# A change to a kernel

A Trainium2 kernel in raw Bass. Each change is traced through the code before it is run; then its result is given, and at the end why.

## The inputs

The reference program's inputs, by name, type and shape:

~~~text
L0_attn_x: float32 [4, 2048, 512]
L0_attn_W_kv_down: float32 [512, 128]
L0_attn_W_k_up: float32 [128, 512]
L0_attn_W_v_up: float32 [128, 512]
L0_attn_W_q: float32 [512, 512]
L0_attn_W_q_rope: float32 [512, 32]
L0_attn_W_k_rope: float32 [128, 32]
L0_attn_W_o: float32 [512, 512]
L0_ffn_W_r: float32 [512, 512]
L0_ffn_W_k: float32 [512, 512]
L0_ffn_W_v: float32 [512, 512]
L0_ffn_mu_r: float32 [512]
L0_ffn_mu_k: float32 [512]
L0_c: float32 [4, 512]
L0_wmod: float32 [512, 3072]
~~~

## The kernel

This version passes the check below. Parts that the changes do not touch are left out, as marked.

~~~python
from contextlib import ExitStack
import concourse.bass as bass
from concourse import mybir
F32 = mybir.dt.float32
F32R = mybir.dt.float32r
ALU = mybir.AluOpType
ACT = mybir.ActivationFunctionType
AX_X = mybir.AxisListType.X
P = 128
NB, T, D = 4, 2048, 512
NH, HD, DR = 16, 32, 32
DC = 128
CH = 512
NCH = NB * T // CH
TCH = T // CH
NC = D // P
TB = CH // P
GH = P // HD
NG = NH // GH
NU = NG * NB
# ... lines 21 to 23 left out
def as_f32(ap):
    return ap.bitcast(F32)
def waits(eng, *pairs):
    pairs = [(sem, v if isinstance(v, int) else eng.snap(v)) for sem, v in pairs]
    for sem, v in pairs:
        eng.wait_ge(sem, v)
def wait_alone(eng, sem, value, mark):
    eng.wait_ge(sem, value)
    eng.sem_inc(mark, 1)
def three_pass(mm, out, stat, mov, first=True, last=True):
    mm(out, stat[0], mov[0], start=first, stop=False)
    mm(out, stat[1], mov[0], start=False, stop=False)
    return mm(out, stat[0], mov[1], start=False, stop=last)
def setup(nc, keep, dram, scratch, prj):
    with ExitStack() as ctx:
        sb = lambda n, s, d: ctx.enter_context(nc.sbuf_tensor("mod_" + n, s, d))
        sem = lambda n: ctx.enter_context(nc.semaphore("mod_" + n))
# ... lines 41 to 45 left out
        graw, gabs, gate = (sb(n, [NB, 2, D], F32) for n in ("graw", "gabs", "gate"))
        ps_col = ctx.enter_context(nc.psum_tensor("mod_ps_col", [P, 4, NC, NB], F32))
        ps_row = ctx.enter_context(nc.psum_tensor("mod_ps_row", [NB, 6, D], F32))
        c_in, w_in = sem("c_in"), [sem(f"w_in{part}") for part in range(6)]
# ... lines 50 to 52 left out
        w_hi, w_lo = sem("w_hi"), sem("w_lo")
# ... lines 54 to 73 left out
        def _(pool):
            pool.memset(keep["ident_f"][:], 0.0).then_inc(fill, 1)
            pool.memset(keep["mask_qk"][:], 0.0).then_inc(fill, 1)
# ... lines 77 to 82 left out
        def _(dve):
# ... lines 84 to 97 left out
            for i, part in enumerate(COLUMN_PARTS):
                dve.wait_ge(row_ready, i + 1)
                dve.tensor_copy(rows[:, i, :], ps_row[:, part, :]).then_inc(rows_ready, 1)
# ... lines 101 to 113 left out
            for i, (raw, (hi, lo)) in enumerate(prj["weights"]):
                dve.wait_ge(w_hi, i + 1)
                dve.tensor_tensor(lo[:], raw[:], as_f32(hi[:]), ALU.subtract).then_inc(w_lo, 1)
        @block.tensor
        def _(pe):
            pe.wait_ge(s_ready, 1)
            for part in COLUMN_PARTS + GATE_PARTS:
                pe.wait_ge(w_in[part], 16)
                for c in range(NC):
                    mm = pe.matmul(ps_row[:, part, :], s_t[:, c, :], wmod[:, c, part * D:(part + 1) * D],
                                   start=(c == 0), stop=(c == NC - 1))
                mm.then_inc(row_ready, 1)
            pe.wait_ge(filled, 2)
            for i in range(4):
                pe.wait_ge(rows_ready, i + 1)
                for c in range(NC):
                    mm = pe.transpose(ps_col[:, i, c, :], rows[:, i, c * P:(c + 1) * P], keep["ident_f"][0:NB, 0:NB])
                mm.then_inc(col_ready, 1)
# ... lines 132 to 135 left out
def load_projection(sp, dram, prj):
    w_in, x_v = prj["w_in"], dram["x"].rearrange("b (t m p) d -> (b t) p m d", m=TB, p=P)
    sp.dma_start(prj["x_sb"][:], x_v[0]).then_inc(prj["x_in"], 16)
    (draw, _), (qrraw, _), (wraw, _), (krraw, _), (upraw, _) = prj["weights"]
    sp.dma_start(draw[:], dram["w_down"].rearrange("(c p) n -> p c n", p=P)).then_inc(w_in, 16)
    qr = dram["w_qr"].rearrange("(c p) n -> p c n", p=P)
    sp.dma_start(qrraw[:, :, 0:DR], qr).then_inc(w_in, 16)
    sp.dma_start(qrraw[:, :, DR:DR + DR // 2], qr[:, :, DR // 2:]).then_inc(w_in, 16)
    sp.dma_start(qrraw[:, :, DR + DR // 2:], qr[:, :, 0:DR // 2]).then_inc(w_in, 16)
    sp.dma_start(wraw[:], dram["w_q"].rearrange("(c p) n -> p c n", p=P)).then_inc(w_in, 16)
    sp.dma_start(krraw[:, 0:DR], dram["w_kr"]).then_inc(w_in, 16)
    sp.dma_start(krraw[:, DR:DR + DR // 2], dram["w_kr"][:, DR // 2:]).then_inc(w_in, 16)
    sp.dma_start(krraw[:, DR + DR // 2:], dram["w_kr"][:, 0:DR // 2]).then_inc(w_in, 16)
    sp.dma_start(upraw[:, 0, :], dram["w_kup"]).then_inc(w_in, 16)
    sp.dma_start(upraw[:, 1, :], dram["w_vup"]).then_inc(w_in, 16)
    sp.dma_start(prj["rot_tab"][:], dram["rope"][0]).then_inc(prj["tab_in"], 16)
def projection_buffers(nc, ctx):
    sb = lambda n, s, d: ctx.enter_context(nc.sbuf_tensor("prj_" + n, s, d))
    pair = lambda n, s: (sb(n + "_hi", s, F32R), sb(n + "_lo", s, F32R))
# ... lines 155 to 158 left out
    for n in ("w_in", "x_in", "tab_in"):
        prj[n] = ctx.enter_context(nc.semaphore("prj_" + n))
    return prj
def projection(nc, keep, dram, scratch, prj, ops):
    with ExitStack() as ctx:
        sb = lambda n, s, d: ctx.enter_context(nc.sbuf_tensor("prj_" + n, s, d))
        sem = lambda n: ctx.enter_context(nc.semaphore("prj_" + n))
        pair = lambda n, s: (sb(n + "_hi", s, F32R), sb(n + "_lo", s, F32R))
        w_down, w_qr, w_q, w_kr, w_up = (w for raw, w in prj["weights"])
        x_sb, rot_tab, x_in, tab_in = (prj[n] for n in ("x_sb", "rot_tab", "x_in", "tab_in"))
# ... lines 169 to 181 left out
        ps_t = ctx.enter_context(nc.psum_tensor("prj_ps_t", [P, NC, CH], F32))
        ps = ctx.enter_context(nc.psum_tensor("prj_ps_proj", [P, 4, CH], F32))
# ... lines 184 to 192 left out
        IDX = {g: i for i, g in enumerate(GRP)}
# ... lines 194 to 203 left out
        sp_mark, dve_mark = sem("sp_mark"), sem("dve_mark")
        block = ctx.enter_context(nc.Block())
        @block.sync
        def _(sp):
            x_v = dram["x"].rearrange("b (t m p) d -> (b t) p m d", m=TB, p=P)
            sp.wait_ge(xn_ready, TB)
            sp.dma_start(x_sb[:], x_v[1]).then_inc(x_in, 16)
# ... lines 211 to 213 left out
            def body(n, load_x, load_tab):
                if load_x:
                    wait_alone(sp, xn_ready, TB * (n + 1) + TB, sp_mark)
                    sp.dma_start(x_sb[:], x_v[n + 2]).then_inc(x_in, 16)
                wait_alone(sp, hi_ready, len(HI) * n + HI["q3"], sp_mark)
                sp.dma_start(to["q_hi"][n], as_f32(q[0][:])).then_inc(st_q, 16)
                wait_alone(sp, *was_taken("q3", n), sp_mark)
                wait_alone(sp, *was_taken("q2", n), sp_mark)
                wait_alone(sp, *was_taken("q1", n), sp_mark)
                wait_alone(sp, *was_taken("q0", n), sp_mark)
                sp.dma_start(to["q_lo"][n], as_f32(q[1][:])).then_inc(st_q, 16)
                wait_alone(sp, rot_hi, 2 * n + 2, sp_mark)
                if load_tab:
                    sp.dma_start(rot_tab[:], dram["rope"][n + 1]).then_inc(tab_in, 16)
                for j in range(2):
                    sp.dma_start(to_r[0][j][n], as_f32(rot[0][:, j, :])).then_inc(st_r, 16)
                wait_alone(sp, rot_lo, 2 * n + 2, sp_mark)
                for j in range(2):
                    sp.dma_start(to_r[1][j][n], as_f32(rot[1][:, j, :])).then_inc(st_r, 16)
                wait_alone(sp, hi_ready, len(HI) * n + HI["k3"], sp_mark)
                sp.dma_start(to["k_hi"][n], as_f32(k[0][:])).then_inc(st_k, 16)
                for g in ("k3", "k2", "k1", "k0"):
                    wait_alone(sp, *was_taken(g, n), sp_mark)
                sp.dma_start(to["k_lo"][n], as_f32(k[1][:])).then_inc(st_k, 16)
                for g in ("v0", "v1", "v2", "v3"):
                    wait_alone(sp, *was_taken(g, n), sp_mark)
# ... lines 240 to 251 left out
        def _(dve):
            for t in taken:
                dve.sem_inc(t, 1)
            def layernorm(n):
                dve.wait_ge(x_in, 16 * n + 16)
                for m in range(TB):
                    dve.bn_stats(stats[:, m, :], x_sb[:, m, :]).then_inc(bn_done, 1)
# ... lines 259 to 263 left out
            def normalise(n, reuse):
# ... lines 265 to 267 left out
                for m in range(TB):
                    dve.tensor_scalar(xn[:, m, :], x_sb[:, m, :], mv[:, m, 0:1], rstd[:, m:m + 1],
                                      ALU.subtract, ALU.mult).then_inc(xn_ready, 1)
            def modulate(n, reuse):
                for c in range(NC):
# ... lines 273 to 275 left out
                    dve.tensor_scalar(h_f[:, c, :], ps_t[:, c, :], keep["mod"][:, 1, c, bass.ds(n, 1)],
                                      keep["mod"][:, 0, c, bass.ds(n, 1)], ALU.mult, ALU.add).then_inc(hf_ready, 1)
# ... lines 278 to 289 left out
            def low_part(g, dst, hi, n, store, per):
# ... lines 291 to 294 left out
                dve.tensor_tensor(dst, ps[:, b, :], as_f32(hi), ALU.subtract).then_inc(taken[b], 1)
# ... lines 296 to 323 left out
        def _(act):
            for s in (st_q, st_k, st_v, st_r):
                act.sem_inc(s, 1)
            def split_h(n, c, reuse):
# ... lines 328 to 330 left out
                act.copy(h[0][:, c, :], h_f[:, c, :]).then_inc(hhi_ready, 1)
            def high_part(g, dst, n, store, per):
# ... lines 333 to 335 left out
                act.copy(dst, ps[:, IDX[g] % 4, :]).then_inc(hi_ready, 1)
            def take_v(m, n):
# ... lines 338 to 340 left out
                act.copy(v_sb[:, :, m, :], ps[:, b, :].rearrange("p (g c) -> p g c", g=NG)).then_inc(taken[b], 1)
            def rotary_high(j, n):
                act.wait_ge(rot_sum, 2 * n + j + 1)
                act.wait_ge(st_r, 64 * n + 1)
                act.copy(rot[0][:, j, :], rot_f[:, j, :]).then_inc(rot_hi, 1)
# ... lines 346 to 370 left out
        def _(pool):
            def inv_std(n):
                pool.wait_ge(veps_done, n + 1)
                pool.tensor_tensor(rstd[:], veps[:], keep["minus_half"][:], ALU.pow).then_inc(rstd_done, 1)
            def low_h(n):
                for c in range(NC):
                    pool.wait_ge(hhi_ready, NC * n + c + 1)
                    pool.tensor_tensor(h[1][:, c, :], h_f[:, c, :], as_f32(h[0][:, c, :]), ALU.subtract).then_inc(hlo_ready, 1)
            def low_rotary(j, n):
                pool.wait_ge(rot_hi, 2 * n + j + 1)
                pool.tensor_tensor(rot[1][:, j, :], rot_f[:, j, :], as_f32(rot[0][:, j, :]), ALU.subtract).then_inc(rot_lo, 1)
# ... lines 382 to 394 left out
        def _(pe):
            mm = pe.matmul
            def transposes(n, reuse):
# ... lines 398 to 400 left out
                for c in range(NC):
                    for m in range(TB):
                        last = pe.transpose(ps_t[:, c, m * P:(m + 1) * P], xn[:, m, c * P:(c + 1) * P], keep["ident_f"][:])
                    last.then_inc(t_ready, 1)
            def over_channels(g, w, lo_col, width, n):
                pe.wait_ge(*bank_free(g, n))
                for c in range(NC):
                    if IDX[g] == 0:
                        pe.wait_ge(hlo_ready, NC * n + c + 1)
                    last = three_pass(mm, ps[0:width, IDX[g] % 4, :],
                                      [a[:, c, lo_col:lo_col + width] for a in w], [a[:, c, :] for a in h],
                                      first=(c == 0), last=(c == NC - 1))
                last.then_inc(grp_ready, 1)
            def from_latent(g, stat, mov, width, n):
                pe.wait_ge(*bank_free(g, n))
                three_pass(mm, ps[0:width, IDX[g] % 4, :], stat, mov).then_inc(grp_ready, 1)
# ... lines 417 to 439 left out
STEPS = [TB * (j + 1) for j in range(TCH)]
FIRST = [sum(STEPS[:j]) for j in range(TCH)]
NSTEP = sum(STEPS)
RING = 5
# ... lines 444 to 446 left out
SHARE_OF = ("TTTT", "GGGGTGGG", "GGGTGGGGTGGG", "GGGTGGGTGGGGTGGG")
# ... lines 448 to 457 left out
def max_pieces(j):
    return [(j, hh, r, kc) for kc in range(j + 1) for hh in range(GH) for r in range(TB)]
def room(s):
    if s == NSTEP:
        return CH // 2
    return step_width(s) * (2 if any(s - FIRST[j] in (2, 3) for j in range(1, TCH)) else 5) // 5
def maximum_plan():
    plan = {t: [] for t in range(NU * NSTEP)}
    early = lambda it: it[-1] == 0
    spans = []
    for u in range(NU):
# ... lines 469 to 471 left out
        else:
            spans += [(u - 1, mine[0] + [it for it in mine[2] if early(it)] + mine[1], range(23, NSTEP + 1)),
                      (u, [it for it in mine[2] if not early(it)] + mine[3], range(2, 22))]
    for u, items, steps in spans:
        seen, done = 0, 0
        for s in steps:
            seen += room(s)
            upto = len(items) * seen // sum(map(room, steps))
            plan[NSTEP * u + s] += items[done:upto]
            done = upto
    for t in range(NU * NSTEP - 1, -1, -1):
        for it in plan[t]:
            if it[2] != "turn" and it[1:] == max_pieces(it[1])[-1]:
                plan[t + 1].append((*it[:2], "turn"))
    return plan
def operands(nc, ctx):
    sb = lambda n, s, d: ctx.enter_context(nc.sbuf_tensor("att_" + n, s, d))
# ... lines 489 to 496 stand in the diff
        return scratch[a][i % NCH][:, None, :].broadcast_to([DR, GH, CH])
    def load_q_a(u, j):
        i = TCH * u + j
        for row, src in ((0, heads["q_hi"][i]), (HD, rotary("qr_hi", i)),
                         (2 * HD, heads["q_hi"][i]), (3 * HD, rotary("qr_hi", i))):
            sp.dma_start(as_f32(ops["q_a"][j][row:row + HD, :, :]), src).then_inc(ops["q_in"][j], 16)
    def load_q_b(u, j):
        i = TCH * u + j
        for row, src in ((0, heads["q_lo"][i]), (HD, rotary("qr_lo", i))):
            sp.dma_start(as_f32(ops["q_b"][j][row:row + HD, :, :]), src).then_inc(ops["qb_in"][j], 16)
    def load_k_a(u, j):
        i = TCH * u + j
        for row, src in ((0, heads["k_hi"][i]), (HD, rotary("kr_hi", i)),
                         (2 * HD, heads["k_lo"][i]), (3 * HD, rotary("kr_lo", i))):
            sp.dma_start(as_f32(ops["k_a"][row:row + HD, :, j * CH:(j + 1) * CH]), src).then_inc(ops["k_in"][j], 16)
    def load_k_b(u, j):
        i = TCH * u + j
        for row, src in ((0, heads["k_hi"][i]), (HD, rotary("kr_hi", i))):
            sp.dma_start(as_f32(k_b[row:row + HD, :, j * CH:(j + 1) * CH]), src).then_inc(kb_in[j], 16)
# ... lines 516 to 532 stand in the diff
        neg_max = sb("neg_max", [GH * TB, TCH, P], F32R)
        rden, *o_sb = (sb(n, [P, CH], F32) for n in ("rden", "o_sb0", "o_sb1"))
        ps_s = [ctx.enter_context(nc.psum_tensor(f"att_ps_s{i}", [P, CH], F32)) for i in range(SBANKS)]
        ps_o = ctx.enter_context(nc.psum_tensor("att_ps_o", [P, CH], F32))
        ps_d = ctx.enter_context(nc.psum_tensor("att_ps_d", [P, CH], F32))
        ps_m = ctx.enter_context(nc.psum_tensor("att_ps_m", [P, MBANKS, CH], F32))
        q_in, k_in, qb_in, v_in = (ops[n] for n in ("q_in", "k_in", "qb_in", "v_in"))
        kb_in = [sem(f"kb_in{j}") for j in range(TCH)]
        m_in = [sem(f"m_in{j}") for j in range(TCH)]
        scores_ready = sem("scores_ready")
# ... lines 543 to 550 left out
        o_stored = sem("o_stored")
# ... lines 552 to 563 left out
        assert NSTEP % RING == 0
# ... lines 565 to 571 left out
        CLOSED = [j for j in range(TCH) if set(SHARE_OF[j]) != {"T"}]
        def denominators_ready(u, j):
            if j not in CLOSED:
                return pv_done, NSTEP * u + FIRST[j] + STEPS[j] + RING
            return den_ready, len(CLOSED) * u + CLOSED.index(j) + 2
        STEP_OF = [(u, j, i) for u in range(NU) for j in range(TCH) for i in range(STEPS[j])]
        CLOSE_AT = {NSTEP * u + FIRST[j] + STEPS[j] - 1 + LAG: (u, j) for u in range(NU) for j in range(TCH)}
# ... lines 579 to 583 left out
        sp_mark, pool_mark = sem("sp_mark"), sem("pool_mark")
        block = ctx.enter_context(nc.Block())
        @block.sync
        def _(sp):
            load_q_a, load_q_b, load_k_a, load_k_b, load_v, (heads, rotary) = operand_loads(sp, scratch, ops, k_b, kb_in)
# ... lines 589 to 591 left out
            def load_k_next(u):
                i = TCH * u
                for row, src in ((0, heads["k_hi"][i]), (HD, rotary("kr_hi", i)),
                                 (2 * HD, heads["k_lo"][i]), (3 * HD, rotary("kr_lo", i))):
                    sp.dma_start(as_f32(k_next[row:row + HD, :, :]), src).then_inc(kn_in, 16)
            def place_max(u, j):
                wait_alone(sp, piece_taken, turned(u, j), sp_mark)
                sp.dma_start(as_f32(q_b[j][2 * HD:2 * HD + 1, :, :]).rearrange("o h (r t) -> o (h r) t", t=P),
                             as_f32(neg_max[:, j, :])).then_inc(m_in[j], 16)
# ... lines 601 to 606 stand in the diff
                if nxt:
# ... lines 608 to 623 stand in the diff
                        wait_alone(sp, scores_ready, GH * (NSTEP * u + FIRST[TCH - 1] + TB * (c + 1)), sp_mark)
                        load_k_a(u + 1, c)
                        load_k_b(u + 1, c)
                        wait_alone(sp, pv_done, NSTEP * u + FIRST[TCH - 1] + TB * (c + 1) + RING, sp_mark)
                        load_v(u + 1, c)
                        if c == 1:
                            place_max(u + 1, 0)
                    wait_alone(sp, scores_ready, GH * (NSTEP * u + NSTEP), sp_mark)
# ... lines 632 to 635 left out
                    wait_alone(sp, pv_done, NSTEP * (u + 1) + RING, sp_mark)
# ... lines 637 to 640 left out
            wait_alone(sp, m_in[0], 16, sp_mark)
# ... lines 642 to 644 left out
            for u in range(NU):
                body(u, u + 1 < NU)
            store_o(NU - 1, TCH - 1)
            sp.wait_ge(o_stored, 16 * NU * TCH)
        @block.scalar
        def _(act):
            act.sem_inc(probs_ready, SBANKS)
            def place_first_max(j):
                act.wait_ge(piece_taken, turned(0, j))
                act.dma_start(as_f32(q_b[j][2 * HD:2 * HD + 1, :, :]).rearrange("o h (r t) -> o (h r) t", t=P),
                              as_f32(neg_max[:, j, :])).then_inc(m_in[j], 16)
            act.sem_inc(o_copied, 1)
            def exponentials(t):
                u, j, i = STEP_OF[t]
                c0 = max(0, i - TB * j) * P
                for hh in range(GH):
                    act.wait_ge(scores_ready, GH * t + hh + 1)
# ... lines 662 to 667 left out
            def take_output(u, j):
                act.wait_ge(pv_done, NSTEP * u + FIRST[j] + STEPS[j] + RING)
                if TCH * u + j >= 2:
                    act.wait_ge(o_stored, 16 * (TCH * u + j - 1))
                act.copy(o_sb[j % 2][:], ps_o[:]).then_inc(o_copied, 1)
# ... lines 673 to 681 left out
        def _(dve):
# ... lines 683 to 685 left out
            def maxima(items):
                for item in items:
# ... lines 688 to 693 left out
                    _, _, hh, r, kc = item
# ... lines 695 to 729 left out
        def _(pool):
            pool.sem_inc(sum_added, len(SHARES))
            pool.sem_inc(den_ready, 1)
            pool.memset(as_f32(k_b[2 * HD:2 * HD + 1, :, :]), 1.0).then_inc(ones_ready, 1)
# ... lines 734 to 738 left out
            def body(u):
                for j in range(TCH):
                    for i in range(STEPS[j]):
                        s = FIRST[j] + i
                        c0 = CH - step_width(s)
                        new = probs[s % RING][:, :, c0:CH]
                        steps = shares.get((j, i), ())
                        if i < TB * j and steps:
                            pool.wait_ge(probs_ready, heads_ready(u, s, GH - 1))
                        if i >= TB * j:
                            wait_alone(pool, probs_ready, heads_ready(u, s, GH - 1), pool_mark)
# ... lines 750 to 752 left out
                        if len(steps) == 2:
                            pool.wait_ge(den_ready, len(CLOSED) * u + CLOSED.index(j) + 1)
                            pool.tensor_tensor(sum_g[:], probs[(FIRST[j] + steps[0]) % RING][:], new, ALU.add).then_inc(sum_added, 1)
                        elif steps:
                            pool.wait_ge(sum_added, summed(u, j, i) - 1)
                            pool.tensor_tensor(sum_g[:, :, c0:CH], sum_g[:, :, c0:CH], new, ALU.add).then_inc(sum_added, 1)
# ... lines 759 to 761 left out
        def _(pe):
            mm = pe.matmul
# ... lines 764 to 766 left out
            def maximum(item):
# ... lines 768 to 772 left out
                if item[2] == "turn":
                    pe.wait_ge(max_ready, LAST.index((u, *max_pieces(j)[-1])) + 1)
                    pe.transpose(ps_m[0:GH * TB, bank, 0:P], row_max[:, j, :], keep["ident_f"][:]).then_inc(piece_ready, 1)
                    return
                _, _, hh, r, kc = item
                if hh == 0 and r == 0:
# ... lines 779 to 785 left out
                keys = k_next[:, hh, 0:width] if from_next(item) else k_a[:, hh, kc * CH:kc * CH + width]
                mm(ps_m[:, bank, 0:width], q_a[j][:, hh, r * P:(r + 1) * P], keys, start=True, stop=True).then_inc(piece_ready, 1)
            def scores(u, j, i, hh):
                s = FIRST[j] + i
                at = GH * (NSTEP * u + s) + hh
                bank = at % SBANKS
                c0 = max(0, i - TB * j) * P
                need = [(probs_ready, at + 1)]
                if i == 0 and hh == 0:
                    need += [(qb_in[j], 2 * 16 * (u + 1)), (m_in[j], 16 * u + 16)]
                if i == TB * j and hh == 0:
                    need += [(k_in[j], loads(u)), (kb_in[j], 2 * 16 * (u + 1))]
# ... lines 798 to 804 stand in the diff
                    last = mm(out[hh * HD:(hh + 1) * HD, c0:CH], stat(hh), mov[:, hh, c0:CH],
                              start=start, stop=stop, skip_group_check=True)
                return last
            ones = lambda hh: keep["ones32"][:]
            def weighted_values(u, j, i):
                s = FIRST[j] + i
                c0 = max(0, i - TB * j) * P
                if i >= TB * j:
                    pe.wait_ge(cleared, future_cleared(u, j, i))
                else:
                    pe.wait_ge(probs_ready, heads_ready(u, s, GH - 1))
# ... lines 816 to 819 left out
                last = over_keys(ps_o, lambda hh: v[:, i // TB, i % TB, hh * HD:(hh + 1) * HD], probs[s % RING],
                                 start=(i == 0), stop=(i == STEPS[j] - 1), c0=c0)
                if SHARE_OF[j][i] == "T":
                    first = i == SHARE_OF[j].index("T")
                    if first:
                        pe.wait_ge(den_taken, TCH * u + j + 1)
                    last = over_keys(ps_d, ones, probs[s % RING], start=first,
                                     stop=(j not in CLOSED and i == STEPS[j] - 1), c0=c0)
                last.then_inc(pv_done, 1)
            def close_denominators(u, j):
                if "T" not in SHARE_OF[j]:
                    pe.wait_ge(den_taken, TCH * u + j + 1)
                pe.wait_ge(sum_added, summed(u, j, SHARE_OF[j].rindex("G")))
                last = over_keys(ps_d, ones, sum_g, start=("T" not in SHARE_OF[j]), stop=True)
                last.then_inc(den_ready, 1)
# ... lines 835 to 837 left out
            for t in range(NU * NSTEP + LAG):
                parts = [lambda hh=hh: scores(*STEP_OF[t], hh) for hh in range(GH) if t < NU * NSTEP]
                if t > LAG and t % 2 == 1:
                    parts.append(lambda: [weighted_values(*STEP_OF[due]) for due in (t - LAG - 1, t - LAG)])
                items = PLAN.get(t, [])
                for n, part in enumerate(parts):
                    part()
                    for it in items[len(items) * n // len(parts):len(items) * (n + 1) // len(parts)]:
# ... lines 846 to 862 stand in the diff
        mv = sb("mv", [P, TB, 2], F32)
        veps = sb("veps", [P, TB], F32)
        rstd = sb("rstd", [P, TB], F32)
# ... lines 866 to 883 stand in the diff
        x1_ready, x1_copied = sem("x1_ready"), sem("x1_copied")
        bn_done, mv_done, veps_done, rstd_done = sem("bn_done"), sem("mv_done"), sem("veps_done"), sem("rstd_done")
        xn_ready, t_ready, h2_ready, carry_ready = sem("xn_ready"), sem("t_ready"), sem("h2_ready"), sem("carry_ready")
        diff_ready = sem("diff_ready")
        mix_ready, mix_hi, mix_lo = ([sem(f"{a}_{g}") for g in "rk"] for a in ("mix_ready", "mix_hi", "mix_lo"))
# ... lines 889 to 891 left out
        IDX = {g: i for i, g in enumerate(GRP)}
# ... lines 893 to 903 left out
            return (taken[m], 1) if isinstance(n, int) and n == 0 else was_taken(f"o{m}", n - 1)
        dve_mark, pool_mark, sp_mark = sem("dve_mark"), sem("pool_mark"), sem("sp_mark")
        block = ctx.enter_context(nc.Block())
        @block.sync
        def _(sp):
# ... lines 909 to 928 stand in the diff
                if ahead:
                    wait_alone(sp, att_lo, NG * (n + 2), sp_mark)
                    sp.dma_start(att_f[:], att_v[n + 2]).then_inc(att_in, 16)
                    wait_alone(sp, x1_ready, TB * (n + 2), sp_mark)
                    sp.dma_start(x_sb[:], x_v[n + 2]).then_inc(x_in, 16)
                wait_alone(sp, y_ready, TB * n + TB + 1, sp_mark)
                sp.dma_start(y_v[n], x1_kept[:]).then_inc(y_stored, 16)
            with sp.Fori(0, NCH - 2) as n:
                body(n, True)
            body(NCH - 2, False)
            body(NCH - 1, False)
            sp.wait_ge(y_stored, 16 * NCH + 1)
        @block.vector
        def _(dve):
# ... lines 943 to 956 stand in the diff
            def layernorm(n):
                for m in range(TB):
                    dve.wait_ge(x1_ready, TB * n + m + 1)
                    dve.bn_stats(stats[:, m, :], x1[:, m, :]).then_inc(bn_done, 1)
                wait_alone(dve, bn_done, TB * n + TB, dve_mark)
# ... lines 962 to 965 left out
            def normalise(n):
                dve.wait_ge(rstd_done, n + 1)
                for m in range(TB):
                    dve.tensor_scalar(xn[:, m, :], x1[:, m, :], mv[:, m, 0:1], rstd[:, m:m + 1],
                                      ALU.subtract, ALU.mult).then_inc(xn_ready, 1)
            def carry(n, reuse):
                if reuse:
                    dve.wait_ge(h2_ready, NC * n)
                dve.wait_ge(carry_ready, n + 1)
                dve.tensor_scalar(h2[:, :, 0:1], h2[:, :, CH:CH + 1], keep["carry_flag"][:, bass.ds(n, 1)], None,
                                  ALU.mult).then_inc(carry_ready, 1)
                dve.wait_ge(carry_ready, n + 2)
            def modulate(n, c):
                dve.wait_ge(t_ready, NC * n + c + 1)
                dve.tensor_scalar(h2[:, c, 1:1 + CH], ps_t[:, c, :], keep["mod"][:, 3, c, bass.ds(n, 1)],
                                  keep["mod"][:, 2, c, bass.ds(n, 1)], ALU.mult, ALU.add).then_inc(h2_ready, 1)
            def shift(n, c):
# ... lines 983 to 985 left out
                dve.tensor_tensor(diff[:, c, :], h2[:, c, 1:1 + CH], h2[:, c, 0:CH], ALU.subtract).then_inc(diff_ready, 1)
# ... lines 987 to 993 left out
            def mix_low(n, c, j):
                dst = (mix_r, mix_k)[j]
                dve.wait_ge(mix_hi[j], NC * n + c + 1)
                dve.tensor_tensor(dst[1][:, c, :], mix_f[:, c % 2, j, :], as_f32(dst[0][:, c, :]),
                                  ALU.subtract).then_inc(mix_lo[j], 1)
# ... lines 999 to 1021 left out
            def value_out(n, m):
                dve.wait_ge(*ready(f"v{m}", n))
                dve.wait_ge(gate_ready, TB * n + m + 1)
                dve.tensor_tensor(gate_r[:, m, :], ps[:, m, :], gate_r[:, m, :], ALU.mult).then_inc(taken[m], 1)
            def body(n, nxt):
                if nxt:
                    attention_out(n + 1)
# ... lines 1029 to 1031 left out
                    if m == 1 and nxt:
                        normalise(n + 1)
                if nxt:
                    carry(n + 1, True)
                    token_shift(n + 1, lambda m: value_out(n, m))
# ... lines 1037 to 1052 stand in the diff
            body(NCH - 1, False)
        @block.scalar
        def _(act):
            act.sem_inc(y_stored, 1)
            def split_attention(n):
                act.wait_ge(att_in, 16 * n + 16)
                for g in range(NG):
                    act.copy(att[0][:, g, :], att_f[:, g, :]).then_inc(att_hi, 1)
            def mix_high(n, j):
                dst = (mix_r, mix_k)[j]
                for c in range(NC):
                    act.wait_ge(mix_ready[j], NC * n + c + 1)
                    act.copy(dst[0][:, c, :], mix_f[:, c % 2, j, :]).then_inc(mix_hi[j], 1)
            def keep_x1(n):
                act.wait_ge(y_stored, 16 * n + 1)
                for m in range(TB):
                    act.wait_ge(x1_ready, TB * n + m + 1)
                    act.copy(x1_kept[:, m, :], x1[:, m, :]).then_inc(x1_copied, 1)
            def key_high(n, m):
                act.wait_ge(actf_ready, NC * n + m + 1)
                act.copy(kact[0][:, m, :], act_f[:, m % 2, :]).then_inc(act_hi, 1)
            def body(n, nxt, after):
                for m in range(TB):
                    act.wait_ge(*ready(f"r{m}", n))
                    act.wait_ge(y_ready, TB * n + 1)
                    act.activation(gate_r[:, m, :], ps[:, m, :], ACT.Sigmoid).then_inc(taken[m], 1)
# ... lines 1079 to 1084 left out
                    key_high(n, m)
                if nxt:
                    mix_high(n + 1, 0)
                    if after:
                        act.wait_ge(*ready("v3", n))
# ... lines 1090 to 1097 stand in the diff
            mix_high(0, 0)
            act.wait_ge(grp_ready, 4)
            split_attention(1)
            mix_high(0, 1)
            with act.Fori(0, NCH - 2) as n:
                body(n, True, True)
            body(NCH - 2, True, False)
# ... lines 1105 to 1114 stand in the diff
                    pool.wait_ge(*o_taken(m, n))
                    pool.tensor_tensor(x1[:, m, :], x1[:, m, :], x_sb[:, m, :], ALU.add).then_inc(x1_ready, 1)
            def inv_std(n):
                pool.wait_ge(veps_done, n + 1)
                pool.tensor_tensor(rstd[:], veps[:], keep["minus_half"][:], ALU.pow).then_inc(rstd_done, 1)
            def body(n, nxt, after):
                b = n // TCH
                for m in range(TB):
                    wait_alone(pool, *was_taken(f"r{m}", n), pool_mark)
                    pool.tensor_tensor(gate_r[:, m, :], gate_r[:, m, :],
                                       gate[:, bass.ds(b, 1), 1, :].rearrange("p o d -> p (o d)"), ALU.mult).then_inc(gate_ready, 1)
# ... lines 1126 to 1128 left out
                for m in range(NC):
                    pool.wait_ge(act_hi, NC * n + m + 1)
                    pool.tensor_tensor(kact[1][:, m, :], act_f[:, m % 2, :], as_f32(kact[0][:, m, :]), ALU.subtract).then_inc(act_lo, 1)
                for m in range(TB):
                    pool.wait_ge(*was_taken(f"v{m}", n))
                    pool.wait_ge(x1_copied, TB * n + m + 2)
# ... lines 1135 to 1145 stand in the diff
            body(NCH - 1, False, False)
        @block.tensor
        def _(pe):
            mm = pe.matmul
            def token_rows(g, act_pair, w, m, n, low_ready):
                pe.wait_ge(*bank_free(g, n))
                for c in range(NC):
                    if m == 0:
                        pe.wait_ge(low_ready, NC * n + c + 1)
# ... lines 1155 to 1166 stand in the diff
            def transposes(n, reuse):
                pe.wait_ge(xn_ready, TB * n + TB)
                if reuse:
                    pe.wait_ge(h2_ready, NC * n)
                for c in range(NC):
                    for m in range(TB):
                        last = pe.transpose(ps_t[:, c, m * P:(m + 1) * P], xn[:, m, c * P:(c + 1) * P], keep["ident_f"][:])
                    last.then_inc(t_ready, 1)
            def keys(m, n):
                pe.wait_ge(*bank_free(f"k{m}", n))
                for c in range(NC):
                    last = three_pass(mm, ps[:, m, :], [a[:, c, m * P:(m + 1) * P] for a in w_k],
                                      [a[:, c, :] for a in mix_k], first=(c == 0), last=(c == NC - 1))
                last.then_inc(grp_ready, 1)
            def body(n, nxt):
                for m in range(TB):
                    token_rows(f"r{m}", mix_r, w_r, m, n, mix_lo[0])
                if nxt:
                    attention_out(n + 1, True)
                pe.wait_ge(mix_lo[1], NC * (n + 1))
                for m in range(NC):
                    keys(m, n)
                if nxt:
# ... lines 1190 to 1207 stand in the diff
            body(NCH - 1, False)
def rope_table():
    import numpy as np
    inv_freq = (np.float32(1.0) / np.float32(10000.0) ** (np.arange(0, DR, 2, dtype=np.float32) / np.float32(DR))).astype(np.float32)
    angle = np.outer(np.arange(T, dtype=np.float32), inv_freq).astype(np.float32).T
# ... lines 1213 to 1215 left out
    return np.ascontiguousarray(np.tile(chunks, (NB, 1, 1)))
def adaln_block(nc, dram, out):
    def scratch_of(name, shape):
        return nc.dram_tensor(name, shape, F32, kind="Internal").ap()
    slots = NG * NCH
    scratch = {a: scratch_of("s_" + a, (slots, P, CH)) for a in ("q_hi", "q_lo", "k_hi", "k_lo", "o")}
    scratch["v"] = scratch_of("s_v", (slots, P, TB, P))
    scratch["gate"] = scratch_of("s_gate", (NB, 2, D))
    for a in ("qr_hi", "qr_lo", "kr_hi", "kr_lo"):
        scratch[a] = scratch_of("s_" + a, (NCH, DR, CH))
    with ExitStack() as ctx:
        sb = lambda n, s, d: ctx.enter_context(nc.sbuf_tensor(n, s, d))
        keep = {
            "ident_f": sb("ident_f", [P, P], F32),
            "mask_qk": sb("mask_qk", [P, CH], F32),
            "ones32": sb("ones32", [P, HD], F32), "minus_half": sb("minus_half", [P, TB], F32),
# ... lines 1232 to 1245 stand in the diff
    "w_r": "L0_ffn_W_r", "w_k": "L0_ffn_W_k", "w_v": "L0_ffn_W_v", "mu_r": "L0_ffn_mu_r", "mu_k": "L0_ffn_mu_k",
    "c": "L0_c", "wmod": "L0_wmod",
}
def kernel(**inputs):
    import numpy as _np
# ... lines 1251 to 1254 left out
    arrays, dram = {}, {}
    for short, name in _INS.items():
        a = _np.ascontiguousarray(inputs[name])
        arrays[f"in_{short}_dram"] = a
        dram[short] = nc.dram_tensor(f"in_{short}_dram", a.shape, _mybir.dt.from_np(a.dtype), kind="ExternalInput").ap()
    table = rope_table()
    arrays["rope_dram"] = table
    dram["rope"] = nc.dram_tensor("rope_dram", table.shape, _mybir.dt.float32, kind="ExternalInput").ap()
    out = nc.dram_tensor("out_dram", (NB, T, D), _mybir.dt.float32, kind="ExternalOutput").ap()
    adaln_block(nc, dram, out)
    r = _run(nc, [arrays], core_ids=[0])
    return r.results[0]["out_dram"]
~~~

## The check

Each version is built for the chip and then run in the instruction-level simulator with its race detector on. The run must end, and the outputs must be finite and agree with the reference within bounds. A version can fail by a data race, a semaphore race, a deadlock, NaN or inf, wrong values, a read of memory that it has not written, or a refusal by the build. The simulator fills memory that was never written with NaN and refuses most reads of bytes that still belong to an earlier tile.

## Change 1, to the kernel above

~~~diff
--- before.py
+++ after.py
@@ -489,8 +489,19 @@
     sems = lambda n: [ctx.enter_context(nc.semaphore(f"att_{n}{j}")) for j in range(TCH)]
     return {"k_a": sb("k_a", [P, GH, T], F32R), "v": sb("v", [P, TCH, TB, P], F32),
             "q_a": [sb(f"q_a{j}", [P, GH, CH], F32R) for j in range(2)],
-            "q_b": [sb("q_b0", [2 * HD + 1, GH, CH], F32R)],
+            "q_b": [sb("q_b0", [P, GH, CH], F32R)],
             "q_in": sems("q_in"), "k_in": sems("k_in"), "qb_in": sems("qb_in"), "v_in": sems("v_in")}
+def raw_views(nc):
+    with ExitStack() as ctx:
+        ctx.enter_context(nc.sbuf_tensor("under_raw", [P, GH * T + TCH * TB * P], F32))
+        names = ("w_o", "w_r", "w_v", "w_k", "att")
+        return {n: ctx.enter_context(nc.sbuf_tensor("raw_" + n, [P, NC, D], F32)) for n in names}
+def late_operands(nc, ctx, ops):
+    sb = lambda n: ctx.enter_context(nc.sbuf_tensor("att_" + n, [P, GH, CH], F32R))
+    ops["q_a"].append(sb("q_a2"))
+    ops["k_next"] = sb("k_next")
+    ops["w_in"] = [ctx.enter_context(nc.semaphore(f"ffn_w_in_{a}")) for a in "orkv"]
+    ops["att_in"] = ctx.enter_context(nc.semaphore("ffn_att_in"))
 def operand_loads(sp, scratch, ops, k_b=None, kb_in=None):
     heads = {a: scratch[a].rearrange("n (h r) t -> n r h t", h=GH) for a in ("q_hi", "q_lo", "k_hi", "k_lo")}
     def rotary(a, i):
@@ -516,17 +527,17 @@
     def load_v(u, j):
         sp.dma_start(ops["v"][:, j, :, :], scratch["v"][TCH * u + j]).then_inc(ops["v_in"][j], 16)
     return load_q_a, load_q_b, load_k_a, load_k_b, load_v, (heads, rotary)
-def attention(nc, keep, scratch, ops):
+def attention(nc, keep, scratch, ops, dram):
     with ExitStack() as ctx:
         sb = lambda n, s, d: ctx.enter_context(nc.sbuf_tensor("att_" + n, s, d))
         sem = lambda n: ctx.enter_context(nc.semaphore("att_" + n))
         k_a, v = ops["k_a"], ops["v"]
         k_b = sb("k_b", [2 * HD + 1, GH, T], F32R)
-        ops["q_a"] += [sb(f"q_a{j}", [P, GH, CH], F32R) for j in range(2, TCH)]
+        ops["q_a"].append(sb("q_a3", [P, GH, CH], F32R))
         ops["q_b"] += [sb(f"q_b{j}", [2 * HD + 1, GH, CH], F32R) for j in range(1, TCH)]
         q_a, q_b = ops["q_a"], ops["q_b"]
         probs = [sb(f"probs{i}", [P, GH, CH], F32) for i in range(RING)]
-        k_next = sb("k_next", [P, GH, CH], F32R)
+        k_next = ops["k_next"]
         sum_g = sb("sum_g", [P, GH, CH], F32)
         piece_max = sb("piece_max", [P, TCH, GH * TB, TCH], F32)
         row_max = sb("row_max", [P, TCH, GH * TB], F32)
@@ -601,6 +612,18 @@
             def store_o(u, j):
                 wait_alone(sp, o_ready, TCH * u + j + 2, sp_mark)
                 sp.dma_start(scratch["o"][TCH * u + j], o_sb[j % 2][:]).then_inc(o_stored, 16)
+            def load_weight(i):
+                name = ("w_o", "w_r", "w_k", "w_v")[i]
+                sp.dma_start(ops["raw"][name][:], dram[name].rearrange("(c p) n -> p c n", p=P)).then_inc(ops["w_in"][i], 16)
+            def load_for_last_stage(j):
+                wait_alone(sp, scores_ready, GH * (NSTEP * (NU - 1) + FIRST[j] + STEPS[j]), sp_mark)
+                if j == 0:
+                    wait_alone(sp, o_stored, 16 * (TCH * (NU - 2)), sp_mark)
+                    sp.dma_start(ops["raw"]["att"][:], scratch["o"].rearrange("(g n) p t -> n p g t", g=NG)[0]).then_inc(ops["att_in"], 16)
+                    load_weight(0)
+                    load_weight(3)
+                else:
+                    load_weight(j)
             def body(u, nxt):
                 if u:
                     store_o(u - 1, TCH - 1)
@@ -608,16 +631,22 @@
                     load_k_next(u + 1)
                     wait_alone(sp, scores_ready, GH * (NSTEP * u + STEPS[0]), sp_mark)
                     load_q(u + 1, 0)
+                else:
+                    load_for_last_stage(0)
                 store_o(u, 0)
                 place_max(u, 2)
                 if nxt:
                     wait_alone(sp, scores_ready, GH * (NSTEP * u + FIRST[1] + STEPS[1]), sp_mark)
                     load_q(u + 1, 1)
+                else:
+                    load_for_last_stage(1)
                 store_o(u, 1)
                 place_max(u, 3)
                 if nxt:
                     wait_alone(sp, scores_ready, GH * (NSTEP * u + FIRST[2] + STEPS[2]), sp_mark)
                     load_q(u + 1, 2)
+                else:
+                    load_for_last_stage(2)
                 store_o(u, 2)
                 if nxt:
                     for c in range(TCH - 1):
@@ -798,7 +827,7 @@
                 waits(pe, *need)
                 out = ps_s[bank]
                 mm(out[:, c0:CH], k_a[:, hh, i * P:(i + 1) * P], q_a[j][:, hh, c0:CH], start=True, stop=False)
-                last = mm(out[:, c0:CH], k_b[:, hh, i * P:(i + 1) * P], q_b[j][:, hh, c0:CH], start=False, stop=True)
+                last = mm(out[:, c0:CH], k_b[:, hh, i * P:(i + 1) * P], q_b[j][0:2 * HD + 1, hh, c0:CH], start=False, stop=True)
                 last.then_inc(scores_ready, 1)
             def over_keys(out, stat, mov, start, stop, c0=0):
                 for hh in range(GH):
@@ -846,17 +875,19 @@
                         maximum(it)
                 if t in CLOSE_AT and CLOSE_AT[t][1] in CLOSED:
                     close_denominators(*CLOSE_AT[t])
-def feedforward(nc, keep, dram, scratch, out):
+def feedforward(nc, keep, dram, scratch, out, ops):
     with ExitStack() as ctx:
         sb = lambda n, s, d: ctx.enter_context(nc.sbuf_tensor("ffn_" + n, s, d))
         sem = lambda n: ctx.enter_context(nc.semaphore("ffn_" + n))
         pair = lambda n, s: (sb(n + "_hi", s, F32R), sb(n + "_lo", s, F32R))
-        w_o, w_r, w_k, w_v = (pair(n, [P, NC, D]) for n in ("w_o", "w_r", "w_k", "w_v"))
+        w_o, w_r = ([ops["k_a"][:, k, :].rearrange("p (c n) -> p c n", c=NC) for k in two] for two in ((0, 1), (2, 3)))
+        w_k = ops["k_next"], sb("w_k_lo", [P, NC, D], F32R)
+        w_v = pair("w_v", [P, NC, D])
         mu = sb("mu", [P, 2, NC], F32)
         gate = sb("gate", [P, NB, 2, D], F32)
         att_f = sb("att_f", [P, NG, CH], F32)
         att = pair("att", [P, NG, CH])
-        x_sb = sb("x_sb", [P, TB, D], F32)
+        x_sb = ops["v"].rearrange("p a b c -> p (a b c)").rearrange("p (m d) -> p m d", m=TB)
         x1 = sb("x1", [P, TB, D], F32)
         x1_kept = sb("x1_kept", [P, TB, D], F32)
         stats = sb("stats", [P, TB, 6], F32)
@@ -866,18 +897,20 @@
         h2 = sb("h2", [P, NC, 1 + CH], F32)
         diff = sb("diff", [P, NC, CH], F32)
         mix_f = sb("mix_f", [P, 2, 2, CH], F32)
-        mix_r, mix_k = pair("mix_r", [P, NC, CH]), pair("mix_k", [P, NC, CH])
+        mix_r, mix_k = (ops["q_a"][0], ops["q_a"][1]), (ops["q_a"][2], ops["q_b"][0])
         gate_r = sb("gate_r", [P, TB, D], F32)
         relu = sb("relu", [P, 2, CH], F32)
         act_f = sb("act_f", [P, 2, CH], F32)
         ps_t = ctx.enter_context(nc.psum_tensor("ffn_ps_t2", [P, NC, CH], F32))
         ps = ctx.enter_context(nc.psum_tensor("ffn_ps_ffn", [P, 4, CH], F32))
         xn = diff
-        w_raw = (diff, x1, x1_kept, gate_r)
+        w_raw = [ops["raw"][n] for n in ("w_o", "w_r", "w_k", "w_v")]
+        first_att = ops["raw"]["att"]
         kact = att
-        w_in = [sem(f"w_in_{a}") for a in "orkv"]
+        w_in, att_in = ops["w_in"], ops["att_in"]
         w_turned, w_hi, w_lo, mu_in, gate_in = (sem(n) for n in ("w_turned", "w_hi", "w_lo", "mu_in", "gate_in"))
-        att_in, x_in, y_stored = sem("att_in"), sem("x_in"), sem("y_stored")
+        wo_hi, wo_lo, gate_rest = sem("wo_hi"), sem("wo_lo"), sem("gate_rest")
+        x_in, y_stored = sem("x_in"), sem("y_stored")
         att_hi, att_lo = sem("att_hi"), sem("att_lo")
         grp_ready = sem("grp_ready")
         taken = [sem(f"taken{s}") for s in range(4)]
@@ -909,20 +942,15 @@
             x_v = dram["x"].rearrange("b (t m p) d -> (b t) p m d", m=TB, p=P)
             y_v = out.rearrange("b (t m p) d -> (b t) p m d", m=TB, p=P)
             att_v = scratch["o"].rearrange("(g n) p t -> n p g t", g=NG)
-            def load_weight(i):
-                name = ("w_o", "w_r", "w_k", "w_v")[i]
-                sp.dma_start(w_raw[i][:], dram[name].rearrange("(c p) n -> p c n", p=P)).then_inc(w_in[i], 16)
-            load_weight(1)
-            load_weight(0)
-            sp.dma_start(att_f[:], att_v[0]).then_inc(att_in, 16)
-            load_weight(2)
+            def load_gate(b):
+                sp.dma_start(gate[:, b:b + 1, :, :], scratch["gate"][None, b:b + 1].broadcast_to([P, 1, 2, D])).then_inc(gate_rest if b else gate_in, 16)
+            load_gate(0)
             sp.dma_start(x_sb[:], x_v[0]).then_inc(x_in, 16)
-            sp.dma_start(gate[:], scratch["gate"][None].broadcast_to([P, NB, 2, D])).then_inc(gate_in, 16)
-            load_weight(3)
             sp.dma_start(mu[:, 0, :], dram["mu_r"].rearrange("(c p) -> p c", p=P), allow_slow_non_contiguous=True).then_inc(mu_in, 16)
             sp.dma_start(mu[:, 1, :], dram["mu_k"].rearrange("(c p) -> p c", p=P), allow_slow_non_contiguous=True).then_inc(mu_in, 16)
-            sp.wait_ge(att_lo, NG)
             sp.dma_start(att_f[:], att_v[1]).then_inc(att_in, 16)
+            for b in range(1, NB):
+                load_gate(b)
             sp.wait_ge(x1_ready, TB)
             sp.dma_start(x_sb[:], x_v[1]).then_inc(x_in, 16)
             def body(n, ahead):
@@ -943,14 +971,17 @@
             dve.sem_inc(x1_copied, 1)
             dve.sem_inc(y_ready, 1)
             dve.memset(h2[:], 0.0).then_inc(carry_ready, 1)
+            def output_weight_low(c):
+                dve.wait_ge(wo_hi, c + 1)
+                dve.tensor_tensor(w_o[1][:, c, :], w_raw[0][:, c, :], as_f32(w_o[0][:, c, :]), ALU.subtract).then_inc(wo_lo, 1)
             def weight_low(i):
                 w = (w_o, w_r, w_k, w_v)[i]
-                dve.wait_ge(w_hi, i + 1)
-                dve.tensor_tensor(w[1][:], ps_t[:] if i else w_raw[0][:], as_f32(w[0][:]), ALU.subtract).then_inc(w_lo, 1)
-            def attention_out(n):
+                dve.wait_ge(w_hi, i)
+                dve.tensor_tensor(w[1][:], ps_t[:], as_f32(w[0][:]), ALU.subtract).then_inc(w_lo, 1)
+            def attention_out(n, part=range(TB)):
                 b = n // TCH
                 dve.wait_ge(x1_copied, TB * n + 1)
-                for m in range(TB):
+                for m in part:
                     dve.wait_ge(*o_ready(m, n))
                     dve.tensor_tensor(x1[:, m, :], ps[:, m, :], gate[:, bass.ds(b, 1), 0, :].rearrange("p o d -> p (o d)"),
                                       ALU.mult).then_inc(taken[m], 1)
@@ -1037,16 +1068,19 @@
                 else:
                     for m in range(TB):
                         value_out(n, m)
-            weight_low(0)
+            for c in range(NC):
+                output_weight_low(c)
             weight_low(1)
+            dve.wait_ge(gate_in, 16)
+            attention_out(0, range(0, 2))
             weight_low(2)
-            dve.wait_ge(gate_in, 16)
-            attention_out(0)
+            attention_out(0, range(2, TB))
             layernorm(0)
             weight_low(3)
             normalise(0)
             carry(0, False)
             dve.wait_ge(mu_in, 32)
+            dve.wait_ge(gate_rest, 16 * (NB - 1))
             token_shift(0, lambda m: None)
             with dve.Fori(0, NCH - 1) as n:
                 body(n, True)
@@ -1090,8 +1124,11 @@
                         split_attention(n + 2)
                     mix_high(n + 1, 1)
             act.wait_ge(w_in[0], 16)
-            act.copy(w_o[0][:], w_raw[0][:]).then_inc(w_hi, 1)
-            split_attention(0)
+            act.wait_ge(att_in, 16)
+            for g in range(NG):
+                act.copy(att[0][:, g, :], first_att[:, g, :]).then_inc(att_hi, 1)
+                act.copy(w_o[0][:, g, :], w_raw[0][:, g, :]).then_inc(wo_hi, 1)
+            act.wait_ge(att_lo, NG)
             for i, w in enumerate((w_r, w_k, w_v)):
                 act.wait_ge(w_turned, NC * (i + 1))
                 act.copy(w[0][:], ps_t[:]).then_inc(w_hi, 1)
@@ -1105,10 +1142,10 @@
             body(NCH - 1, False, False)
         @block.gpsimd
         def _(pool):
-            def low_attention(n):
+            def low_attention(n, src=att_f):
                 for g in range(NG):
                     pool.wait_ge(att_hi, NG * n + g + 1)
-                    pool.tensor_tensor(att[1][:, g, :], att_f[:, g, :], as_f32(att[0][:, g, :]), ALU.subtract).then_inc(att_lo, 1)
+                    pool.tensor_tensor(att[1][:, g, :], src[:, g, :], as_f32(att[0][:, g, :]), ALU.subtract).then_inc(att_lo, 1)
             def residual(n):
                 for m in range(TB):
                     pool.wait_ge(x_in, 16 * n + 16)
@@ -1135,11 +1172,12 @@
                     pool.tensor_tensor(x1_kept[:, m, :], x1_kept[:, m, :], gate_r[:, m, :], ALU.add).then_inc(y_ready, 1)
                 if after:
                     low_attention(n + 2)
-            pool.wait_ge(gate_in, 16)
-            low_attention(0)
+            low_attention(0, first_att)
             residual(0)
             inv_std(0)
             low_attention(1)
+            pool.wait_ge(gate_in, 16)
+            pool.wait_ge(gate_rest, 16 * (NB - 1))
             with pool.Fori(0, NCH - 2) as n:
                 body(n, True, True)
             body(NCH - 2, True, False)
@@ -1155,12 +1193,16 @@
                     last = three_pass(mm, ps[:, m, :], [a[:, c, m * P:(m + 1) * P] for a in act_pair],
                                       [a[:, c, :] for a in w], first=(c == 0), last=(c == NC - 1))
                 last.then_inc(grp_ready, 1)
-            def attention_out(n, reuse):
-                pe.wait_ge(att_lo, NG * n + NG)
-                for m in range(TB):
+            def attention_out(n, reuse, part=range(TB)):
+                if reuse:
+                    pe.wait_ge(att_lo, NG * n + NG)
+                for m in part:
                     if reuse:
                         pe.wait_ge(*bank_free(f"o{m}", n - 1))
                     for c in range(NG):
+                        if not reuse and m == 0:
+                            pe.wait_ge(att_lo, c + 1)
+                            pe.wait_ge(wo_lo, c + 1)
                         last = three_pass(mm, ps[:, m, :], [a[:, c, m * P:(m + 1) * P] for a in att],
                                           [a[:, c, :] for a in w_o], first=(c == 0), last=(c == NG - 1))
                     last.then_inc(grp_ready, 1)
@@ -1190,18 +1232,20 @@
                     transposes(n + 1, True)
                 for m in range(TB):
                     token_rows(f"v{m}", kact, w_v, m, n, act_lo)
-            for i in (1, 2, 3):
-                if i == 3:
-                    pe.wait_ge(w_lo, 1)
-                    attention_out(0, False)
+            def turn_weight(i):
                 pe.wait_ge(w_in[i], 16)
                 if i > 1:
-                    pe.wait_ge(w_lo, i)
+                    pe.wait_ge(w_lo, i - 1)
                 for c in range(NC):
                     for m in range(NC):
                         last = pe.transpose(ps_t[:, c, m * P:(m + 1) * P], w_raw[i][:, m, c * P:(c + 1) * P], keep["ident_f"][:])
                     last.then_inc(w_turned, 1)
-            pe.wait_ge(w_lo, 4)
+            turn_weight(1)
+            attention_out(0, False, range(0, 2))
+            turn_weight(2)
+            attention_out(0, False, range(2, TB))
+            turn_weight(3)
+            pe.wait_ge(w_lo, 3)
             transposes(0, False)
             with pe.Fori(0, NCH - 1) as n:
                 body(n, True)
@@ -1232,14 +1276,17 @@
             "carry_flag": sb("carry_flag", [P, NCH], F32),
             "mod": sb("mod", [P, 4, NC, NCH], F32),
         }
+        raw = raw_views(nc)
         with ExitStack() as held:
             ops = operands(nc, held)
             with ExitStack() as first:
                 prj = projection_buffers(nc, first)
                 setup(nc, keep, dram, scratch, prj)
                 projection(nc, keep, dram, scratch, prj, ops)
-            attention(nc, keep, scratch, ops)
-        feedforward(nc, keep, dram, scratch, out)
+            late_operands(nc, held, ops)
+            ops["raw"] = raw
+            attention(nc, keep, scratch, ops, dram)
+            feedforward(nc, keep, dram, scratch, out, ops)
 _INS = {
     "x": "L0_attn_x", "w_down": "L0_attn_W_kv_down", "w_kup": "L0_attn_W_k_up", "w_vup": "L0_attn_W_v_up",
     "w_q": "L0_attn_W_q", "w_qr": "L0_attn_W_q_rope", "w_kr": "L0_attn_W_k_rope", "w_o": "L0_attn_W_o",
~~~

### Trace

1. The hunks in order.
 - `operands`: `q_b0` grows to 128 partitions. `raw_views` makes an `under_raw` pad and five F32 names, then frees them. `late_operands` makes `q_a2`, `k_next`, `w_in[4]` and `att_in`.
 - `attention`: takes `dram`; only `q_a3` is allocated locally; `k_next` comes from `ops`.
 - SP of attention: `load_for_last_stage(0..2)` when `u = 15`.
 - Scores: `q_b[j]` sliced to 65 rows.
 - `feedforward` buffers: `w_o`, `w_r` lie on `k_a`, `w_k` hi on `k_next`, `x_sb` on `v`, `mix_r`/`mix_k` on `q_a0..2` and `q_b0`. New semaphores are `wo_hi`, `wo_lo`, `gate_rest`.
 - Feedforward SP: weight loads and the first attention load leave, the gate is split by batch, and `sp.wait_ge(att_lo, NG)` goes.
 - DVE, ACT, Pool, PE: prologue reordered, `w_hi`/`w_lo` counts drop by one.
 - `adaln_block`: `held` now spans feedforward.

2. Addresses. The pad is 4*2048*4 = 32768 plus 4*4*128*4 = 8192 bytes, exactly `k_a` plus `v`. Each raw name is 4*512*4 = 8192 bytes. With stack allocation the order `w_o, w_r, w_v, w_k, att` lands on `q_a0, q_a1, q_b0, q_a2, k_next`; `first` closes before `late_operands` runs. The names agree with the index list `w_o, w_r, w_k, w_v` in `w_raw` and `load_weight`.

3. Space in feedforward. The held tensors add 32+8+24+8+8 = 80 KiB. Removed are `w_o` 16, `w_r` 16, `w_k` hi 8, `x_sb` 8, `mix_r` 16, `mix_k` 16, which is 80 KiB. The total is unchanged; attention's is too, since `q_a2` and `k_next` only move.

4. Do the early loads overwrite live operands at `u = 15`? `STEPS` is 4, 8, 12, 16, `FIRST` 0, 4, 12, 24, `NSTEP` 40. For `j = 0` SP waits for 4*(600+4) = 2416 scores, then writes `k_next`, `q_a0`, `q_b0`.
 - Maxima for `j = 0`, `j = 1` and the early part of `j = 2` of unit 15 sit in unit 14's steps 23 to 40, the last being t = 600. PE runs in program order, so they precede the scores of t = 603.
 - `from_next` itself is left out. However `load_k_next(u + 1)` already overwrites `k_next` near the start of a unit, before any scores wait, so later maxima cannot depend on it.
 - `q_a1` is written after step 12. `q_a2` is written after step 24, and the remaining `j = 2` maxima end by step 21. These are ordered through `scores_ready`.

5. Is the first attention row stored in DRAM before it is read? `att_v[0]` takes slots 0, 16, 32, 48. SP waits `o_stored >= 16*56`. The preceding `store_o(14, 3)` needs ACT's copy of index 59, which waited for 16*58. The value is therefore already passed on ordered increments, and slot 48 is eleven stores back.

6. Can SP block? Each new score wait stands where the `nxt` branch waited for the same score count, and the new `o_stored` wait is already passed (step 5), so `place_max(15, 2)` and `place_max(15, 3)` still precede the scores they feed.

7. `att_in` deserves care. The attention stage issues one DMA on it; feedforward SP issues `att_f[:] <- att_v[1]` with no wait before it, and ACT does `act.wait_ge(att_in, 16)`. Could the second DMA's increments meet that wait? The Trainium skill's DMA page warns that two DMAs in flight on one semaphore can fill each other's count. The first is issued at step 4 of 40 of the last unit, and before the block ends SP issues `store_o(15, 0..3)` on the same queue and waits `o_stored` for 16*64. Both loads leave from SP, but formally no increment of the first is waited for before the second. This stays open as a possible semaphore race. Against it, `o_stored` shows how increments of one queue are treated: ACT's wait for 16*(i-1) runs while store i-1 may be outstanding, and that form passes the check. In time the first load finishes long before.

8. Feedforward prologue by hand. ACT waits `w_in[0]`, `att_in`, then four pairs of `att_hi`, `wo_hi`. Pool makes `att_lo` 1..4 from `first_att`; DVE makes `wo_lo` 1..4. ACT waits `att_lo` 4, then copies `w_r`, `w_k`, `w_v` on `w_turned` 4, 8, 12. Since `w_k` hi is `k_next`, which is also `first_att`, the wait for `att_lo` 4 closes that reuse for ACT and Pool.

9. PE order: turn 1, outputs 0-1, turn 2 (`w_lo` 1), outputs 2-3, turn 3 (`w_lo` 2), `w_lo` 3, transposes. DVE: lows of `w_o`, low 1, outputs 0-1, low 2, outputs 2-3, layernorm, low 3. Turn 2 needs only low 1; DVE's outputs 0-1 precede low 2 and need PE work already issued before turn 2. No cycle. Each reuse of `ps_t` follows DVE's `w_lo`, which implies ACT's `w_hi`, so both readers are done. `ps` banks 0-1 and 2-3 are separate.

10. Reuse of raw bytes by the mixes. ACT's `mix_high(0, 0)` writes `q_a0` after `mix_ready`, later on DVE than every read of raw `w_o`. `q_a1`, `q_a2`, `q_b0` are read by PE turns, which precede `t_ready` of `transposes(0)`, needed by `modulate`. `mix_k` lo needs 128 partitions, which `q_b0` now has. `x_sb` on `v` is loaded only in the later block.

11. Gate. DVE waits `gate_in` 16 before using batch 0 and `gate_rest` 48 before its loop; Pool waits for both before its loop. `residual(0)` reads no gate. The slice `[None, b:b + 1]` gives [1, 1, 2, 512], which broadcasts to the destination's shape.

12. Pool: `inv_std(0)` precedes `low_attention(1)`, whose `att_hi` 8 comes from ACT after `grp_ready` 4 and `att_in` 32. That rewrite of `att` follows PE's four output groups. Matmul operands on `k_a` and `k_next` keep F32R, written by `act.copy` and DVE under those names.

13. Weighing. No certain fault appears on space, values or deadlock. The riskiest new write is the attention row into `k_next`, closed by `wait_alone(sp, scores_ready, ...)` in `load_for_last_stage`. The one open place is the shared `att_in`, a possible semaphore race rather than a certain failure. The forecast is a pass, with that as the leading alternative.

Verdict before the run: it passes the check (chance of passing: 64 in 100).

### Result

The version passed the check. It also gave the right result on a Trainium2 chip.

## Why change 1 passed

A near version failed with a semaphore race:

~~~text
SemaphoreRace: DVE (I-35884) waits for semaphore $198 ffn_gate_in >= 16, which can be met by SP (I-35814) (incremented it to 16) and also by SP (I-35821) (incremented it to 64): on hardware the wait may pass after either.
~~~

From that version to this one:

~~~diff
--- before.py
+++ after.py
@@ -910,5 +910,5 @@
         w_in, att_in = ops["w_in"], ops["att_in"]
         w_turned, w_hi, w_lo, mu_in, gate_in = (sem(n) for n in ("w_turned", "w_hi", "w_lo", "mu_in", "gate_in"))
-        wo_hi, wo_lo = sem("wo_hi"), sem("wo_lo")
+        wo_hi, wo_lo, gate_rest = sem("wo_hi"), sem("wo_lo"), sem("gate_rest")
         x_in, y_stored = sem("x_in"), sem("y_stored")
         att_hi, att_lo = sem("att_hi"), sem("att_lo")
@@ -944,5 +944,5 @@
             att_v = scratch["o"].rearrange("(g n) p t -> n p g t", g=NG)
             def load_gate(b):
-                sp.dma_start(gate[:, b:b + 1, :, :], scratch["gate"][None, b:b + 1].broadcast_to([P, 1, 2, D])).then_inc(gate_in, 16)
+                sp.dma_start(gate[:, b:b + 1, :, :], scratch["gate"][None, b:b + 1].broadcast_to([P, 1, 2, D])).then_inc(gate_rest if b else gate_in, 16)
             load_gate(0)
             sp.dma_start(x_sb[:], x_v[0]).then_inc(x_in, 16)
@@ -1081,5 +1081,5 @@
             carry(0, False)
             dve.wait_ge(mu_in, 32)
-            dve.wait_ge(gate_in, 16 * NB)
+            dve.wait_ge(gate_rest, 16 * (NB - 1))
             token_shift(0, lambda m: None)
             with dve.Fori(0, NCH - 1) as n:
@@ -1177,5 +1177,6 @@
             inv_std(0)
             low_attention(1)
-            pool.wait_ge(gate_in, 16 * NB)
+            pool.wait_ge(gate_in, 16)
+            pool.wait_ge(gate_rest, 16 * (NB - 1))
             with pool.Fori(0, NCH - 2) as n:
                 body(n, True, True)
~~~

The place most easily broken is the gate, now loaded by four DMAs while DVE needs batch 0 early, for `attention_out(0, range(0, 2))`. In the near version all four DMAs incremented `gate_in`, and DVE did `dve.wait_ge(gate_in, 16)` while later loads could be in flight. The message says this wait can be met by SP (I-35814), which raises it to 16, and also by SP (I-35821), which raises it to 64.

The deciding rule is in the message, and the Trainium skill's DMA page gives the mechanism. Up to 16 engines finish independently, so early increments of a later DMA can fill the count before the first has landed. Multiplying would then read a batch 0 row not yet loaded.

Here `gate_rest if b else gate_in` leaves one DMA on `gate_in`, so 16 means all of batch 0. The other three share `gate_rest`, where both waits ask for `16 * (NB - 1)`, which is 48, their whole total. Pool waits for both before its loop. Before the change one DMA loaded the whole gate, so its 16 was also a full count.

`att_in` also carries several loads: the first is issued in the attention stage and the rest in feedforward, and no wait on it is printed between the first and the second. This run reports no race there. What the checker counts as ordering them is not printed; SP's wait on `o_stored` for all its stores, before the end of attention's block, is the likely cause.

The trace in hindsight. Step 11 decided the gate: it gives `gate_in` 16 for batch 0 and `gate_rest` 48 before both loops. It never asks what one shared semaphore would do, which is the real hazard.

Step 7 is false where it says "`o_stored` shows how increments of one queue are treated": the near version's message reports two SP increments of `gate_in` as able to meet one wait, so issue from one queue is not enough by itself to order them. Its doubt about `att_in` is settled by the pass for the checker, without naming the protecting line. Step 4 rests on the left-out `from_next`. The recounted figures hold: 80 KiB each way, 2416 scores, and `o_stored` counts of 16*56 and 16*64 for 56 and 64 stores.

To carry over. When one DMA is split into several and a consumer waits for the first part alone, check that this part has its own semaphore or that the later parts' increments are ordered after the wait or after the first part's increments, and that any wait on a shared one, unless it is already passed on increments ordered before it, counts every increment that is ordered neither after the wait nor after the increments it counts.
